# A change to a kernel

A Trainium2 kernel in raw Bass. Each change is traced through the code before it is run; then its result is given, and at the end why.

## The inputs

From the reference program:

~~~python
kernel_name = 'mk_prb_d2_jaxref_r8_95a273'
~~~

The reference program's inputs, by name, type and shape:

~~~text
L0_attn_x: float32 [2, 1024, 256]
L0_attn_W_rvk: float32 [768, 256]
L0_attn_W_out: float32 [256, 256]
L0_attn_time_decay: float32 [256]
L0_attn_time_first: float32 [256]
L0_ffn_Wr: float32 [256, 4]
L0_ffn_br: float32 [4]
L0_ffn_Wg: float32 [4, 256, 1024]
L0_ffn_Wu: float32 [4, 256, 1024]
L0_ffn_Wd: float32 [4, 1024, 256]
L1_attn_block_values: float32 [128, 64, 64, 16]
L1_attn_cols: int32 [128]
L1_attn_rows: int32 [128]
L1_ffn_weight: float32 [256, 256]
L1_ffn_rram_variation: float32 [256, 256]
~~~

## The kernel

This version passes the check below. Parts that the changes do not touch are left out, as marked.

~~~python
from contextlib import ExitStack
import numpy as np
import concourse.bass as bass
from concourse import mybir
F32 = mybir.dt.float32
I32 = mybir.dt.int32
F32R = mybir.dt.float32r
ALU = mybir.AluOpType
ACT = mybir.ActivationFunctionType
AX = mybir.AxisListType
ds = bass.ds
P = 128
BATCH, SEQ, C = 2, 1024, 256
NT = BATCH * SEQ // P
KC = C // P
NE, FF = 4, 1024
KF = FF // P
MT = NT + NE - 1
LOADS = MT + 2
QT = 512
ROUNDS = BATCH * SEQ // QT
NBLK, BS, KS = 128, 64, 16
NROW = SEQ // BS
TAPS = KS // 2
XW = C + KS
SUPERS = 4
MACROS = 2 * SUPERS
BW = KS * BS // 2
MW = 2 * BW
TRASH = MACROS * TAPS * 2
RING = 4
TH_X, TH_W, SC_W = 0.33, 0.2, 0.6
EPS = 1e-5
UNIT = 12
EXPS = 6
STATE = 5
RP = 6
def col_of(i):
    b, half, m = i // 8, (i % 8) // 4, i % 4
    return (2 * half + b) * QT + m * P
def build(nc, x, w_rvk, w_out, decay, first, w_r, b_r, w_g, w_u, w_d, blocks, cols, rows, w_t, rram, out):
    x_v = x.rearrange("(i p) c -> p i c", p=P)
    out_v = out.rearrange("(i p) c -> p i c", p=P)
    slots_x = nc.dram_tensor("slots_x", (LOADS * P, C), F32).ap()
    slots_y = nc.dram_tensor("slots_y", (MT * P, C), F32).ap()
    with ExitStack() as ctx:
        place = {}
        def sb(name, shape, dt=F32):
            place[name] = -(-nc.sbuf_base // 32) * 32
            return ctx.enter_context(nc.sbuf_tensor(name, shape, dt))
        def over(name, base, first_col, cols_):
            return nc.alloc_sbuf_tensor_at(name, [P, cols_], F32R, offset=place[base] + 4 * first_col)[:, :]
        def bank(name):
            return ctx.enter_context(nc.psum_tensor(name, [P, 512], F32))
        def sem(name):
            return ctx.enter_context(nc.semaphore(name))
# ... lines 57 to 64 left out
        at = 0
        def part(cols_):
            nonlocal at
            at += cols_
            assert at <= NE * per_e
            return big[:, at - cols_:at]
        xc = part(NT * XW).rearrange("p (b i u) -> p b i u", b=BATCH, i=NROW // 2)
        yg_at = at
        yg = part(NT * C).rearrange("p (i c) -> p i c", i=NT)
        tr = sb("tr", [P, KC, NT * P])
        acc_cols = MACROS * MW
        acc = sb("acc", [P, acc_cols + MW])
        x_in = big[:, 0:NT * C].rearrange("p (i c) -> p i c", i=NT)
        xn = big[:, per_e:per_e + NT * C].rearrange("p (i c) -> p i c", i=NT)
        acc_runs = acc[:, :].rearrange("p (g o) -> p g o", o=BS)
        acc_slots = acc[:, 0:acc_cols].rearrange("p (g w) -> p g w", g=MACROS)
        ring = sb("ring", [P, RING, BW])
        w2 = [w.rearrange("p (h j m) -> p h j m", h=2, j=TAPS)
              for w in (kvr0[:, :, :, :, :].rearrange("p a c q t -> p (a c q t)")[:, 0:2 * MW],
                        ring[:, :, :].rearrange("p n w -> p (n w)"), acc[:, 0:2 * MW], acc[:, 2 * MW:4 * MW])]
        spare = part(MW).rearrange("p (h j o) -> p h j o", h=2, j=TAPS)
        halved = part(2 * MW).rearrange("p (h j q o) -> p h j q o", h=2, j=TAPS, q=2)
        wk = big[:, NE * per_e:]
        opq = wk[:, per_r:per_r + STATE * (QT + 1)].rearrange("p (a t) -> p a t", a=STATE)
        o0 = per_r + STATE * (QT + 1)
        b1, b2 = (wk[:, o0 + n * QT:o0 + (n + 1) * QT] for n in range(2))
        b3 = opq[:, 1, 1:QT + 1]
        x1 = wk[:, 0:NT * C].rearrange("p (i c) -> p i c", i=NT)
        x1_rows = x1.rearrange("p (b r) c -> p b r c", b=BATCH)
        o1 = NT * C
        wout_sb = wk[:, o1:o1 + KC * C].rearrange("p (k c) -> p k c", k=KC)
        wt_sb = wk[:, o1 + 512:o1 + 1024].rearrange("p (k c) -> p k c", k=KC)
        rr_sb = wk[:, o1 + 1024:o1 + 1536].rearrange("p (k c) -> p k c", k=KC)
# ... lines 98 to 115 left out
        before = th[:, 0, 0:P]
        after = h[:, 0:P]
# ... lines 118 to 135 left out
        srow_i = sb("srow_i", [P, MACROS], I32)
# ... lines 137 to 143 left out
        mv = sb("mv", [P, NT, 2])
        ve = sb("ve", [P, NT])
        eps = sb("eps", [P, 1])
# ... lines 147 to 189 left out
        py = bank("py")
# ... lines 191 to 194 left out
        eight = four + pt + [py, pr]
# ... lines 196 to 240 left out
        s_y = sem("s_y")
# ... lines 242 to 250 left out
        s_l1 = sem("s_l1")
        s_gy = [sem(f"s_gy{n}") for n in range(4)]
        s_zz = sem("s_zz")
        s_at = sem("s_at")
        s_e = sem("s_e")
        s_a1 = sem("s_a1")
        s_v1 = sem("s_v1")
        s_q0 = sem("s_q0")
        s_q2 = sem("s_q2")
        s_q1 = sem("s_q1")
        s_nm = sem("s_nm")
        s_ln = sem("s_ln")
        s_lo = sem("s_lo")
        s_xq = sem("s_xq")
        s_w1 = sem("s_w1")
        s_qt = sem("s_qt")
        s_qe = sem("s_qe")
        s_f = sem("s_f")
        s_fa = sem("s_fa")
        s_z1 = sem("s_z1")
        s_za = sem("s_za")
        s_sd2 = sem("s_sd2")
        s_sm = sem("s_sm")
        s_ws = [sem(f"s_ws{n}") for n in range(SUPERS)]
        s_sp = sem("s_sp")
        s_sv = sem("s_sv")
        s_o = sem("s_o")
        block = ctx.enter_context(nc.Block())
        N_CONST = 19
        WARM_UP = 12
        E3_TURN = 22
        MID = 8
        CHUNKS = 12
        X_TURN = 29
        EXPS_AT = 19
        SCALED_AT = EXPS_AT + 3
        SOFTMAX_AT = 6
        N_SMALL = 7
        def stepper(s):
            count = [0]
            def step(eng, ins):
                ins.then_inc(s, 1)
                count[0] += 1
                eng.wait_ge(s, count[0])
            return step
        E3_TILE = 9
        ROUND_TILES = 4
        LOOP = 2
        TAIL = LOOP + ROUND_TILES * (ROUNDS - 1)
        MAYBE = MT - 2
        def rest(eng, tile_, finish):
            used = eng.value_load(used_i[0:1, 0:1], min_val=NT, max_val=MT)
            def from_(s):
                if s == MT:
                    return finish(s - 1)
                with eng.If(used > s):
                    tile_(s)
                    from_(s + 1)
                with eng.If(used < s + 1):
                    finish(s - 1)
            from_(MAYBE)
        def skip_counts(eng, pairs_):
            for s_, now, _ in pairs_:
                eng.wait_ge(s_, now)
            for s_, _, more in pairs_:
                eng.sem_inc(s_, more)
        @block.sync
        def _(sp):
            def load_x(n):
                sp.dma_start(x_in[:, 4 * n:4 * n + 4, :], x_v[:, 4 * n:4 * n + 4, :]).then_inc(s_x[n], 16)
# ... lines 321 to 336 left out
            sp.dma_start(slots_y[MAYBE * P:MT * P, :].rearrange("(i p) c -> p i c", p=P),
                         zero.unsqueeze(1).to_broadcast([P, MT - MAYBE, C])).then_inc(s_zf, 16)
            def load_part(e, part_):
                w = big[:, e * per_e:(e + 1) * per_e]
                to = (w[:, 0:up_at], w[:, up_at:down_at], w[:, down_at:])[part_]
                from_ = (w_g, w_u, w_d)[part_][e]
                sp.dma_start(to.rearrange("p (k f) -> p k f", k=KF if part_ == 2 else KC),
                             from_.rearrange("(k p) f -> p k f", p=P)).then_inc(s_we[e], 16)
            def load_chunk(e, part_, q):
                w = big[:, e * per_e:(e + 1) * per_e]
                if part_ == 2:
                    to = w[:, down_at + q * 2 * C:down_at + (q + 1) * 2 * C].rearrange("p (k c) -> p k c", k=2)
                    from_ = w_d[e, q * 2 * P:(q + 1) * 2 * P, :].rearrange("(k p) c -> p k c", p=P)
                else:
                    k, at_ = q // 2, q % 2 * (FF // 2)
                    to = w[:, (up_at if part_ else 0) + k * FF + at_:][:, 0:FF // 2]
                    from_ = (w_u if part_ else w_g)[e, k * P:(k + 1) * P, at_:at_ + FF // 2]
                sp.dma_start(to, from_).then_inc(s_we[e], 16)
            def expert_here(e):
                sp.wait_ge(s_we[e], 16 * (CHUNKS if e else 3))
                sp.sem_inc(s_wt, 1)
            for n in range(RING):
# ... lines 359 to 365 left out
            def refill(n, slot):
                sp.wait_ge(s_ba, n - RING + 1)
                one = blocks[n:n + 1] if isinstance(n, int) else blocks[ds(n, 1)]
                sp.dma_start(ring[:, slot, :], one.rearrange("a p w -> p (a w)")).then_inc(s_bk[slot], 16)
            def refills_with(e, first_turn):
                for m in range(CHUNKS):
                    refill(RING * first_turn + m, m % RING)
                    load_chunk(e, m // 4, m % 4)
            def refills(a_, b_):
                with sp.Fori(a_, b_) as i:
                    for n in range(RING):
                        refill(RING * i + n, n)
# ... lines 378 to 393 left out
            for q in range(4):
                refill(RING * X_TURN + q, q)
                sp.dma_start(x1[:, 4 * q:4 * q + 4, :], x_v[:, 4 * q:4 * q + 4, :]).then_inc(s_l1, 16)
            for q, (to, from_) in enumerate(((wout_sb, w_out), (wt_sb, w_t), (rr_sb, rram))):
                refill(RING * X_TURN + RING + q, q)
                sp.dma_start(to, from_.rearrange("(k p) c -> p k c", p=P)).then_inc(s_l1, 16)
            refill(RING * X_TURN + RING + 3, 3)
            refills(X_TURN + 2, full)
            for n in range(full * RING, NBLK):
                refill(n, n % RING)
            sp.wait_ge(s_ba, NBLK)
            for s in range(SUPERS):
                if s == 2:
                    for n in range(2):
                        sp.wait_ge(s_ws[n], 64)
                for half in range(2):
                    for col in range(2):
                        sp.dma_start(w2[s][64 * col:64 * col + 64, half, :, :].rearrange("p j m -> p (j m)"),
                                     acc_slots[64 * half:64 * half + 64, 2 * s + col, :]).then_inc(s_ws[s], 16)
            sp.wait_ge(s_cv, 1)
            many = sp.value_load(pairs_i[0:1, 0:1], min_val=0, max_val=NBLK)
            with sp.If(many > SUPERS):
                sp.wait_ge(s_y, MT)
                with sp.Fori(0, NBLK) as n:
                    sp.wait_ge(s_sp, n + 1)
                    for col in range(2):
                        sp.dma_start(spare[64 * col:64 * col + 64, :, :, :].rearrange("p h j o -> p h (j o)"),
                                     blocks[ds(n, 1)].rearrange("a (h p) w -> (a p) h w", h=2)).then_inc(s_sd2, 16)
            for n in range(NT // 2):
                sp.wait_ge(s_fa, 2 * n + 2)
# ... lines 424 to 426 left out
        def _(g):
            step = stepper(s_k)
            step(g, g.memset(zero, 0.0))
            step(g, g.memset(eps[:, :], EPS))
            step(g, g.memset(ones[:, :], 1.0))
            step(g, g.memset(ident[:, :], 0.0))
# ... lines 433 to 459 left out
            for c in range(KC):
                whole, hi, lo = (w.rearrange("p k (d c n) -> p k d c n", d=3, c=KC)[:, :, :, c, :]
                                 for w in (wrvk_sb, w_hi, w_lo))
                g.tensor_copy(hi, whole).then_inc(s_wh, 1)
                g.wait_ge(s_wh, 2 + c)
                g.tensor_tensor(lo, whole, hi.bitcast(F32), ALU.subtract).then_inc(s_w2, 1)
            g.memset(acc[:, :], 0.0).then_inc(s_az, 1)
            g.wait_ge(s_pi, 1)
            g.wait_ge(s_xo, NT)
            g.wait_ge(s_zf, 32)
            for i in range(NT):
                g.indirect_dma_start(out=slots_x, out_offset=bass.IndirectOffsetOnAxis(ap=pos_i[:, i:i + 1], axis=0),
                                     in_=xn[:, i, :], in_offset=None).then_inc(s_sc, 16)
            g.wait_ge(s_cv, 1)
            g.wait_ge(s_az, 1)
            def add_block(n, place, turn, first_add=False):
                slot = g.value_load(slot_i[0:1, ds(n, 1)], min_val=0, max_val=TRASH)
                g.wait_ge(s_bk[place], 16 * turn)
                if not first_add:
                    g.wait_ge(s_ba, n)
                a = acc_runs[:, ds(slot, TAPS, 2), :]
                g.tensor_tensor(a, a, ring[:, place, :].rearrange("p (j o) -> p j o", j=TAPS), ALU.add)\
                    .then_inc(s_ba, 1)
            for n in range(RING):
                add_block(n, n, 1, first_add=n == 0)
            with g.Fori(1, NBLK // RING) as i:
                for n in range(RING):
                    add_block(RING * i + n, n, i + 1)
            for n in range(NBLK // RING * RING, NBLK):
                add_block(n, n % RING, n // RING + 1)
            g.wait_ge(s_y, MT)
            for n in range(2):
                g.wait_ge(s_ys[n], 16 * ((MT + 1 - n) // 2 + 1))
            for i in range(NT):
                if i == 4:
                    g.memset(xc[:, :, :, 0:KS - 1], 0.0).then_inc(s_zz, 1)
                g.indirect_dma_start(out=yg[:, i, :], out_offset=None, in_=slots_y,
                                     in_offset=bass.IndirectOffsetOnAxis(ap=pos_i[:, i:i + 1], axis=0))\
                    .then_inc(s_gy[i // 4], 16)
        @block.scalar
        def _(a):
            def high(n):
                a.wait_ge(s_tp, n + 1)
                a.activation(x_hi[:, :, col_of(2 * n):col_of(2 * n) + 2 * P].rearrange("p k (t n) -> p k t n", t=2),
                             turned[n % 3][:, :].rearrange("p (t k n) -> p k t n", t=2, k=KC), ACT.Copy)\
                    .then_inc(s_ta, 1)
            def deviation(m):
                a.wait_ge(s_ve, m + 1)
                a.activation(ve[:, 4 * m:4 * m + 4], mv[:, 4 * m:4 * m + 4, 1], ACT.Sqrt, bias=eps[:, 0:1])\
                    .then_inc(s_sd, 1)
            def normal(m):
                a.wait_ge(s_rs, m + 1)
                for i in range(4 * m, 4 * m + 4):
                    a.activation(xn[:, i, :], x_in[:, i, :], ACT.Identity, bias=nmr[:, i:i + 1],
                                 scale=rstd[:, i:i + 1]).then_inc(s_xo, 1)
            a.wait_ge(s_k, 2)
            a.activation(root0[:, :], eps[:, :], ACT.Sqrt).then_inc(s_q2, 1)
            deviation(0)
            normal(0)
            a.wait_ge(s_rw, 16)
            a.activation(wr_2[:, :, 0:NE], wr_sb[:, :, :], ACT.Copy).then_inc(s_wh, 1)
            high(0)
            deviation(1)
# ... lines 523 to 536 left out
            def piece(j, p, src):
                c, kind = p // 3, p % 3
                a.wait_ge(s_rv, RP * j + p + 1)
                dst = (kvr_loop[:, j - 1] if j else kvr0[:, 0])[:, c, kind, :]
                if kind == 2:
                    a.activation(dst, src[:, :], ACT.Tanh, scale=0.5).then_inc(s_re, 1)
                else:
                    a.activation(dst, src[:, :], ACT.Copy).then_inc(s_re, 1)
            def exps(n, c):
                a.wait_ge(s_wk, UNIT * n + 3)
                a.activation(b2, b1, ACT.Relu).then_inc(s_ex, 1)
                a.activation(b3, b1, ACT.Relu, scale=-1.0).then_inc(s_ex, 1)
                a.wait_ge(s_ex, EXPS * n + 1)
                a.activation(opq[:, 4, 1:QT + 1], b2, ACT.Exp, scale=-1.0).then_inc(s_ex, 1)
                a.wait_ge(s_ex, EXPS * n + 2)
                a.activation(fade, b3, ACT.Exp, scale=-1.0).then_inc(s_ex, 1)
                a.activation(gain, b2, ACT.Exp, scale=-1.0, bias=hs[:, 1, c:c + 1]).then_inc(s_ex, 1)
            def scaled(n, c):
                a.wait_ge(s_wk, UNIT * n + 6)
                a.activation(fade, opq[:, 3, 1:QT + 1], ACT.Copy, scale=cab[:, 1, c:c + 1]).then_inc(s_ex, 1)
            def load_slot_tile(s):
                a.dma_start(xs[:, :], slots_x[ds(s * P, P), :]).then_inc(s_xs, 16)
            def slot_tile_out(s, par):
                a.wait_ge(s_xt, s + 1)
                a.activation(xs_t[:, par, :, :], py[:, C:C + KC * P].rearrange("p (k n) -> p k n", k=KC), ACT.Copy)\
                    .then_inc(s_xe, 1)
                load_slot_tile(s + 1)
            def half_t(s, f):
                a.wait_ge(s_tr, 2 * s + f + 1)
                a.activation(h_t[:, 4 * f:4 * f + 4, :], pt[0][:, :].rearrange("p (k n) -> p k n", k=4), ACT.Copy)\
                    .then_inc(s_ht, 1)
            def tanh(s, f):
                a.wait_ge(s_gu, 2 * s + f + 1)
                a.activation(th[:, f, :], pg[f][:, :], ACT.Tanh, scale=0.5).then_inc(s_th, 1)
            def y_out(s, par, reuse):
                a.wait_ge(s_y, s + 1)
                a.wait_ge(s_ys[par], reuse + 16)
                a.activation(y_sb[:, par, :], py[:, 0:C], ACT.Copy).then_inc(s_ye, 1)
                a.wait_ge(s_ye, s + 1)
                a.dma_start(slots_y[ds(s * P, P), :], y_sb[:, par, :]).then_inc(s_ys[par], 16)
            def tile(s, par, unit=None, first_tile=False, stored=None, late=None):
                tanh(s, 0)
                if late:
                    scaled(*late)
                if not first_tile:
                    half_t(s - 1, 1)
                slot_tile_out(s + 1, 1 - par)
                tanh(s, 1)
                if unit:
                    exps(*unit)
                if not first_tile:
                    y_out(s - 1, 1 - par, stored)
                half_t(s, 0)
# ... lines 590 to 604 left out
            def all_tiles(unit):
                tile(0, 0, unit((1, 1)), first_tile=True)
                tile(1, 1, late=unit((1, 1)), stored=0)
                with a.Fori(0, ROUNDS - 1) as it:
                    for jj in range(ROUND_TILES):
                        u = (it * 2 + (2 + jj // 2), jj // 2)
                        tile(it * ROUND_TILES + (LOOP + jj), (LOOP + jj) % 2,
                             unit(u) if jj % 2 == 0 else None, late=unit(u) if jj % 2 else None,
                             stored=(it * 2 + (LOOP + jj - 1) // 2) * 16)
                for s in range(TAIL, MAYBE):
                    tile(s, s % 2, stored=(s - 1) // 2 * 16)
            a.wait_ge(s_zf, 32)
            a.wait_ge(s_pos, 1)
            e9 = a.value_load(eid_i[0:1, E3_TILE:E3_TILE + 1], min_val=0, max_val=NE - 1)
            with a.If(e9 > NE - 2):
                exps(1, 1)
                scaled(1, 1)
                with a.Fori(1, ROUNDS) as j:
                    for c in range(KC):
                        exps(j * 2 + c, c)
                        scaled(j * 2 + c, c)
                all_tiles(lambda u: None)
            with a.If(e9 < NE - 1):
                all_tiles(lambda u: u)
            def finish(s):
                half_t(s, 1)
                y_out(s, s % 2, s // 2 * 16)
                m = MT - 1 - s
                if m:
                    skip_counts(a, [(s_th, 2 * s + 2, 2 * m), (s_xe, s + 2, m), (s_ht, 2 * s + 2, 2 * m),
                                    (s_ye, s + 1, m)])
                    for q in range(s + 1, MT):
                        a.sem_inc(s_ys[q % 2], 16)
            rest(a, lambda s: tile(s, s % 2, stored=(s - 1) // 2 * 16), finish)
            a.activation(ve[:, 0:1], ve[:, 0:1], ACT.Sqrt).then_inc(s_q0, 1)
            def root(m):
                a.wait_ge(s_v1, m + 1)
                a.activation(ve[:, 4 * m:4 * m + 4], ve[:, 4 * m:4 * m + 4], ACT.Sqrt).then_inc(s_q1, 1)
            for m in range(4):
                root(m)
                a.wait_ge(s_nm, m + 1)
                for i in (4 * m + 2, 4 * m + 3):
                    a.activation(xc[:, i // 8, i % 8, KS - 1:KS - 1 + C], x1[:, i, :], ACT.Identity,
                                 bias=nmr[:, i:i + 1], scale=rstd[:, i:i + 1]).then_inc(s_lo, 1)
            for i in range(NT):
                a.wait_ge(s_qt, i + 1)
                a.activation(xqt_r[:, :, col_of(i):col_of(i) + P],
                             four[i % 2][:, 0:KC * P].rearrange("p (k n) -> p k n", k=KC), ACT.Copy).then_inc(s_qe, 1)
        @block.tensor
        def _(t):
            t.wait_ge(s_k, 7)
            def stay_warm(n):
                for _ in range(n):
                    t.matmul(pr[:, 0:P], ident[:, :], ident[:, :], start=True, stop=True)
            stay_warm(WARM_UP)
            def turn_pair(n):
                t.wait_ge(s_xo, 2 * n + 2)
                if n >= 3:
                    t.wait_ge(s_ta, n - 2)
                    t.wait_ge(s_tv, n - 2)
                for tt in range(2):
                    for k in range(KC):
                        q = (tt * KC + k) * P
                        mm = t.transpose(turned[n % 3][:, q:q + P], xn[:, 2 * n + tt, k * P:(k + 1) * P], ident[:, :])
                mm.then_inc(s_tp, 1)
            def piece(j, p, dst):
                c, kind = p // 3, p % 3
                w0 = (2 - kind) * C + c * P
                parts = [(w, src, k) for k in range(KC) for w, src in ((w_hi, x_hi), (w_lo, x_hi), (w_hi, x_lo))]
                for n, (w, src, k) in enumerate(parts):
                    mm = t.matmul(dst[:, :], w[:, k, w0:w0 + P], src[:, k, j * QT:(j + 1) * QT],
                                  start=(n == 0), stop=(n == len(parts) - 1))
                mm.then_inc(s_rv, 1)
            def logits(m, half):
                t.wait_ge(s_ta, 2 * m + half + 1)
                t.wait_ge(s_tv, 2 * m + half + 1)
                for i in range(4 * m + 2 * half, 4 * m + 2 * half + 2):
                    for q, (src, k) in enumerate((src, k) for src in (x_hi, x_lo) for k in range(KC)):
                        mm = t.matmul(py[:, 2 * NE * i:2 * NE * i + 2 * NE], src[:, k, col_of(i):col_of(i) + P],
                                      wr_2[:, k, :], start=(q == 0), stop=(q == 2 * KC - 1))
                if half:
                    mm.then_inc(s_lg, 1)
            def pieces(q0, q1):
                for q in range(q0, q1):
                    if q >= 5:
                        t.wait_ge(s_re, q - 4)
                    else:
                        t.wait_ge(s_w2, 1 + q // 3)
                        t.wait_ge(s_ta, 7 if q == 4 else 2)
                        t.wait_ge(s_tv, 7 if q == 4 else 2)
                    piece(q // RP, q % RP, ring_banks[q % 5])
            turn_pair(0)
# ... lines 697 to 735 left out
            def gate_up(s, par, f, e):
                for dst, w_at in ((pg[f], 0), (pu[f], up_at)):
                    for k in range(KC):
                        mm = t.matmul(dst[:, :], xs_t[:, par, k, :],
                                      big[:, ds(e * per_e + (w_at + k * FF + 512 * f), 512)],
                                      start=(k == 0), stop=(k == KC - 1))
                mm.then_inc(s_gu, 1)
            def turn_h(s, f, first_half=False):
                t.wait_ge(s_h, 2 * s + f + 1)
                if not first_half:
                    t.wait_ge(s_ht, 2 * s + f)
                for k in range(4):
                    q = 4 * f + k
                    mm = t.transpose(pt[0][:, k * P:(k + 1) * P], h[:, q * P:(q + 1) * P], ident[:, :])
                mm.then_inc(s_tr, 1)
            def turn_slots(s, py_free=None):
                t.wait_ge(s_xs, 16 * (s + 1))
                if py_free is not None:
                    t.wait_ge(s_ye, py_free)
                for k in range(KC):
                    mm = t.transpose(py[:, C + k * P:C + (k + 1) * P], xs[:, k * P:(k + 1) * P], ident[:, :])
                mm.then_inc(s_xt, 1)
            def down(s, after_turn=0):
                e = t.value_load(eid_i[0:1, ds(s, 1)], min_val=0, max_val=NE - 1)
                t.wait_ge(s_ht, 2 * s + 2)
                t.wait_ge(s_ye, s)
                t.wait_ge(s_xe, s + 2 + after_turn)
                for k in range(KF):
                    mm = t.matmul(py[:, 0:C], h_t[:, k, :], big[:, ds(e * per_e + (down_at + k * C), C)],
                                  start=(k == 0), stop=(k == KF - 1))
                mm.then_inc(s_y, 1)
            def tile(s, par, first_tile=False, py_free=None):
                e = t.value_load(eid_i[0:1, ds(s, 1)], min_val=0, max_val=NE - 1)
                t.wait_ge(s_wt, e + 1)
                t.wait_ge(s_xe, s + 1)
                if not first_tile:
                    t.wait_ge(s_h, 2 * s - 1)
                gate_up(s, par, 0, e)
                if not first_tile:
                    turn_h(s - 1, 1)
                turn_slots(s + 1, py_free)
                if not first_tile:
                    t.wait_ge(s_h, 2 * s)
                gate_up(s, par, 1, e)
                if first_tile:
                    t.wait_ge(s_re, RP * ROUNDS)
                else:
                    down(s - 1, after_turn=1)
                turn_h(s, 0, first_half=first_tile)
            t.wait_ge(s_pos, 1)
            t.wait_ge(s_cv, 1)
            t.wait_ge(s_re, RP * ROUNDS)
            turn_slots(0)
            tile(0, 0, first_tile=True)
            tile(1, 1)
            with t.Fori(0, ROUNDS - 1) as it:
                for jj in range(ROUND_TILES):
                    tile(it * ROUND_TILES + (LOOP + jj), (LOOP + jj) % 2, py_free=it * ROUND_TILES + (LOOP + jj - 1))
            for s in range(TAIL, MAYBE):
                tile(s, s % 2, py_free=s - 1)
            def attend(i):
                t.matmul(eight[i // 2][:, C * (i % 2):C * (i % 2) + C], ident[:, :], x1[:, i, :],
                         start=True, stop=False)
                for k in range(KC):
                    mm = t.matmul(eight[i // 2][:, C * (i % 2):C * (i % 2) + C], tr[:, k, col_of(i):col_of(i) + P], wout_sb[:, k, :],
                                  start=False, stop=(k == KC - 1))
                mm.then_inc(s_at, 1)
            def finish(s):
                t.wait_ge(s_l1, 16 * 7)
                t.wait_ge(s_wk, UNIT * 2 * ROUNDS)
                t.wait_ge(s_h, 2 * s + 1)
                attend(0)
                attend(1)
                turn_h(s, 1)
                attend(2)
                attend(3)
                down(s)
                for i in range(4, MID):
                    attend(i)
                m = MT - 1 - s
                if m:
                    skip_counts(t, [(s_xt, s + 2, m), (s_gu, 2 * s + 2, 2 * m), (s_tr, 2 * s + 2, 2 * m), (s_y, s + 1, m)])
            rest(t, lambda s: tile(s, s % 2, py_free=s - 1), finish)
            for i in range(MID, NT):
                if i == 8:
                    t.wait_ge(s_ht, 2 * MT)
                if i == 12:
                    t.wait_ge(s_ye, MT)
                    t.wait_ge(s_xe, MT + 1)
                attend(i)
            def dense(i):
                t.wait_ge(s_qe, i + 1)
                if i >= 2:
                    t.wait_ge(s_fa, i - 1)
                dst = four[2 + i % 2][:, 0:C]
                parts = [(k, w) for k in range(KC) for w in (wt_hi, wt_lo)]
                for n, (k, w) in enumerate(parts):
                    mm = t.matmul(dst, xqt_r[:, k, col_of(i):col_of(i) + P],
                                  w[:, k, :], start=(n == 0), stop=(n == 2 * KC - 1))
                mm.then_inc(s_f, 1)
            t.wait_ge(s_zz, 1)
            t.wait_ge(s_ba, NBLK)
            cols_of = [t.value_load(scol_i[0:1, s:s + 1], min_val=0, max_val=NROW // 2 - 1) for s in range(SUPERS)]
            for b in range(BATCH):
                t.wait_ge(s_ln, (b + 1) * NT // 4)
                t.wait_ge(s_lo, (b + 1) * NT // 4)
                t.wait_ge(s_a1, (b + 1) * NT // 2)
                for s in range(SUPERS):
                    t.wait_ge(s_ws[s], 64)
                    c = cols_of[s]
                    for tap in range(KS):
                        mm = t.matmul(eight[SUPERS * b + s][:, 0:C], w2[s][:, tap % 2, tap // 2, :],
                                      xc[:, b, ds(c, 1), tap:tap + C].rearrange("p a u -> p (a u)"),
                                      start=(tap == 0), stop=(tap == KS - 1))
                    mm.then_inc(s_z1, 1)
            many = t.value_load(pairs_i[0:1, 0:1], min_val=0, max_val=NBLK)
            with t.If(many > SUPERS):
                t.wait_ge(s_za, 2 * SUPERS)
                t.sem_inc(s_sp, 1)
                with t.Fori(0, NBLK) as n:
                    c = t.value_load(cp_i[0:1, ds(n, 1)], min_val=0, max_val=NROW // 2 - 1)
                    t.wait_ge(s_sm, n * 2 + 2)
                    t.wait_ge(s_sv, n + 1)
                    for tap in range(KS):
                        mm = t.matmul(pt[0][:, :].rearrange("p (b u) -> p b u", b=BATCH),
                                      halved[:, tap % 2, tap // 2, :, :].rearrange("p q o -> p (q o)"),
                                      xc[:, :, ds(c, 1), tap:tap + C].rearrange("p b a u -> p b (a u)"),
                                      start=(tap == 0), stop=(tap == KS - 1))
                    mm.then_inc(s_sp, 1)
            t.wait_ge(s_w1, 1)
            t.wait_ge(s_za, SUPERS)
            for i in range(NT):
                t.wait_ge(s_xq, i // 8 + 1)
                if i >= 2:
                    t.wait_ge(s_qe, i - 1)
                for k in range(KC):
                    mm = t.transpose(four[i % 2][:, k * P:(k + 1) * P], xq[:, i, k * P:(k + 1) * P], ident[:, :])
                mm.then_inc(s_qt, 1)
                if i:
                    dense(i - 1)
            dense(NT - 1)
        @block.vector
        def _(v):
            step = stepper(s_p)
            def moments(m):
                own = range(4 * m, 4 * m + 4)
                v.wait_ge(s_x[m], 16)
                for i in own:
                    ins = v.bn_stats(stats[:, i, :], x_in[:, i, :])
                step(v, ins)
                for i in own:
                    ins = v.bn_aggr(mv[:, i, :], stats[:, i, :])
                ins.then_inc(s_ve, 1)
            def scales(m):
                own = slice(4 * m, 4 * m + 4)
                v.wait_ge(s_sd, m + 1)
                step(v, v.reciprocal(rstd[:, own], ve[:, own]))
                v.scalar_tensor_tensor(out=nmr[:, own], in0=mv[:, own, 0], scalar=-1.0, in1=rstd[:, own],
                                       op0=ALU.mult, op1=ALU.mult).then_inc(s_rs, 1)
            def low(n):
                v.wait_ge(s_ta, n + 1)
                own = slice(col_of(2 * n), col_of(2 * n) + 2 * P)
                v.tensor_tensor(x_lo[:, :, own].rearrange("p k (t n) -> p k t n", t=2),
                                turned[n % 3][:, :].rearrange("p (t k n) -> p k t n", t=2, k=KC),
                                x_hi[:, :, own].bitcast(F32).rearrange("p k (t n) -> p k t n", t=2),
                                ALU.subtract).then_inc(s_tv, 1)
            moments(0)
            scales(0)
# ... lines 904 to 925 left out
            v.scalar_tensor_tensor(out=oh.rearrange(flat), in0=hits, scalar=1.0, in1=oh.rearrange(flat),
                                   op0=ALU.is_equal, op1=ALU.mult).then_inc(s_oh, 1)
            v.tensor_tensor(lg, lg, mx.unsqueeze(2).to_broadcast([P, NT, NE]), ALU.subtract).then_inc(s_sub, 1)
            v.wait_ge(s_cn, 1)
            step(v, v.tensor_tensor_scan(incl.rearrange("p e i -> p (e i)"), new_expert, py[:, 192:256], 0.0,
# ... lines 931 to 965 left out
            step(v, v.tensor_scalar(firstc, seenc, 0.0, None, ALU.is_equal))
            v.tensor_scalar(first_b, ones[:, :], firstc, None, ALU.mult).then_inc(s_fb, 1)
            step(v, v.tensor_tensor(tmp, same, iota_r, ALU.mult))
            step(v, v.tensor_reduce(fidx, tmp, AX.X, ALU.max))
# ... lines 970 to 995 left out
            step(v, v.tensor_tensor(hs[:, 0, :], wv[:, :], uv[:, :], ALU.add))
            v.tensor_scalar(hs[:, 1, :], hs[:, 0, :], 0.0, None, ALU.min).then_inc(s_hs, 1)
            v.wait_ge(s_hs, 1)
            v.tensor_scalar(hs[:, 0, :], hs[:, 0, :], -1.0, 0.0, ALU.mult, ALU.min).then_inc(s_hs, 1)
# ... lines 1000 to 1041 left out
            def act_half(s, f):
                v.wait_ge(s_th, 2 * s + f + 1)
                v.scalar_tensor_tensor(out=th[:, f, :], in0=th[:, f, :], scalar=1.0, in1=pu[f][:, :],
                                       op0=ALU.add, op1=ALU.mult).then_inc(s_ha, 1)
                v.wait_ge(s_ha, 2 * s + f + 1)
                v.scalar_tensor_tensor(out=h[:, 512 * f:512 * f + 512], in0=pg[f][:, :], scalar=0.5,
                                       in1=th[:, f, :], op0=ALU.mult, op1=ALU.mult).then_inc(s_h, 1)
            def tile(s, unit=None, part_a=None, part_b=None, j_static=False):
                act_half(s, 0)
                if unit:
                    wkv(*unit, part_a, j_static)
                act_half(s, 1)
                if unit:
                    wkv(*unit, part_b, j_static)
            PARTS = [((0, 3), (3, 6)), ((6, 9), (9, UNIT))]
            wkv(0, 0, 0, (0, UNIT), j_static=True)
            def all_tiles(unit):
                for s in range(LOOP):
                    tile(s, unit((1, 0, 1)), *PARTS[s], j_static=True)
                with v.Fori(0, ROUNDS - 1) as it:
                    for jj in range(ROUND_TILES):
                        tile(it * ROUND_TILES + (LOOP + jj), unit((it * 2 + (2 + jj // 2), it + 1, jj // 2)), *PARTS[jj % 2])
                for s in range(TAIL, MAYBE):
                    tile(s)
            e9 = v.value_load(eid_i[0:1, E3_TILE:E3_TILE + 1], min_val=0, max_val=NE - 1)
            with v.If(e9 > NE - 2):
                wkv(1, 0, 1, (0, UNIT), j_static=True)
                with v.Fori(1, ROUNDS) as j:
                    for c in range(KC):
                        wkv(j * 2 + c, j, c, (0, UNIT))
                all_tiles(lambda u: None)
            with v.If(e9 < NE - 1):
                all_tiles(lambda u: u)
            def finish(s):
                m = MT - 1 - s
                if m:
                    skip_counts(v, [(s_ha, 2 * s + 2, 2 * m), (s_h, 2 * s + 2, 2 * m)])
            rest(v, tile, finish)
            step = stepper(s_e)
            v.wait_ge(s_l1, 16 * 7)
            pos_w, neg_w = th[:, 0, :].rearrange("p (k c) -> p k c", k=KC), th[:, 1, :].rearrange("p (k c) -> p k c", k=KC)
            step(v, v.tensor_scalar(pos_w, wt_sb, TH_W, SC_W, ALU.is_gt, ALU.mult))
            step(v, v.tensor_scalar(neg_w, wt_sb, -TH_W, -SC_W, ALU.is_lt, ALU.mult))
            step(v, v.tensor_tensor(pos_w, pos_w, neg_w, ALU.add))
            step(v, v.tensor_tensor(pos_w, pos_w, rr_sb, ALU.add))
            step(v, v.tensor_scalar(wt_hi, pos_w, -0.5, None, ALU.mult))
            v.scalar_tensor_tensor(out=wt_lo, in0=pos_w, scalar=-0.5, in1=wt_hi.bitcast(F32), op0=ALU.mult,
                                   op1=ALU.subtract).then_inc(s_w1, 1)
            v.wait_ge(s_q0, 1)
            def sums_of(m):
                v.wait_ge(s_gy[m], 64)
                v.wait_ge(s_at, 4 * m + 4)
                own = range(4 * m, 4 * m + 4)
                for i in own:
                    v.scalar_tensor_tensor(out=x1[:, i, :], in0=yg[:, i, :], scalar=top_w[:, i:i + 1],
                                           in1=eight[i // 2][:, C * (i % 2):C * (i % 2) + C],
                                           op0=ALU.mult, op1=ALU.add).then_inc(s_a1, 1)
                v.wait_ge(s_a1, 4 * m + 4)
                for i in own:
                    ins = v.bn_stats(stats[:, i, :], x1[:, i, :])
                step(v, ins)
                for i in own:
                    ins = v.bn_aggr(mv[:, i, :], stats[:, i, :])
                step(v, ins)
                v.tensor_scalar(ve[:, 4 * m:4 * m + 4], mv[:, 4 * m:4 * m + 4, 1], EPS, None, ALU.add).then_inc(s_v1, 1)
            def normalise(m):
                v.wait_ge(s_q1, m + 1)
                own = slice(4 * m, 4 * m + 4)
                step(v, v.reciprocal(rstd[:, own], ve[:, own]))
                v.scalar_tensor_tensor(out=nmr[:, own], in0=mv[:, own, 0], scalar=-1.0, in1=rstd[:, own],
                                       op0=ALU.mult, op1=ALU.mult).then_inc(s_nm, 1)
                for i in (4 * m, 4 * m + 1):
                    v.tensor_scalar(xc[:, i // 8, i % 8, KS - 1:KS - 1 + C], x1[:, i, :], mv[:, i, 0:1],
                                    rstd[:, i:i + 1], ALU.subtract, ALU.mult).then_inc(s_ln, 1)
            for m in range(4):
                sums_of(m)
                normalise(m)
            v.wait_ge(s_ln, NT // 2)
            def quantise(b):
                v.wait_ge(s_lo, 4 * b + 4)
                src = xc[:, b, :, KS - 1:KS - 1 + C]
                dst = xq[:, 8 * b:8 * b + 8, :]
                step(v, v.tensor_scalar(dst, src, TH_X, None, ALU.is_gt))
                v.scalar_tensor_tensor(out=dst, in0=src, scalar=-TH_X, in1=dst, op0=ALU.is_lt,
                                       op1=ALU.subtract).then_inc(s_xq, 1)
            quantise(0)
            def conv_sums(b):
                for s in range(SUPERS):
                    r = v.value_load(srow_i[0:1, s:s + 1], min_val=0, max_val=NROW // 2 - 1)
                    v.wait_ge(s_z1, b * SUPERS + s + 1)
                    if b or s:
                        v.wait_ge(s_za, b * SUPERS + s)
                    rows_ = x1_rows[:, b, ds(r, 1), :].rearrange("p a c -> p (a c)")
                    v.tensor_tensor(rows_, rows_, eight[SUPERS * b + s][:, 0:C], ALU.add).then_inc(s_za, 1)
            conv_sums(0)
            quantise(1)
            conv_sums(1)
            v.wait_ge(s_za, 2 * SUPERS)
            many = v.value_load(pairs_i[0:1, 0:1], min_val=0, max_val=NBLK)
            with v.If(many > SUPERS):
                v.sem_inc(s_sv, 1)
                with v.Fori(0, NBLK) as n:
                    v.wait_ge(s_sd2, n * 32 + 32)
                    for q in range(2):
                        v.tensor_scalar(halved[:, :, :, q, :], spare[:, :, :, :], own_half[:, ds(n, 1)], None, ALU.mult)\
                            .then_inc(s_sm, 1)
                    r = v.value_load(rows_i[0:1, ds(n, 1)], min_val=0, max_val=NROW // 2 - 1)
                    v.wait_ge(s_sp, n + 2)
                    v.wait_ge(s_sv, n + 1)
                    rows_ = x1_rows[:, :, ds(r, 1), :].rearrange("p b a c -> p b (a c)")
                    v.scalar_tensor_tensor(out=rows_, in0=pt[0][:, :].rearrange("p (b u) -> p b u", b=BATCH),
                                           scalar=spill[:, ds(n, 1)], in1=rows_, op0=ALU.mult, op1=ALU.add)\
                        .then_inc(s_sv, 1)
                v.wait_ge(s_sv, NBLK + 1)
# ... lines 1156 to 1158 left out
def kernel(**inputs):
# ... lines 1160 to 1162 left out
    def chunks(v):
        return v.reshape(KC, P).T
# ... lines 1165 to 1184 left out
    args = {k: nc.dram_tensor(k, v.shape, mybir.dt.from_np(v.dtype), kind="ExternalInput").ap()
            for k, v in arrays.items()}
    out = nc.dram_tensor("out", (BATCH * SEQ, C), F32, kind="ExternalOutput").ap()
# ... lines 1188 to 1191 left out
~~~

## The check

Each version is built for the chip and then run in the instruction-level simulator with its race detector on. The run must end, and the outputs must be finite and agree with the reference within bounds. A version can fail by a data race, a semaphore race, a deadlock, NaN or inf, wrong values, a read of memory that it has not written, or a refusal by the build. The simulator fills memory that was never written with NaN and refuses most reads of bytes that still belong to an earlier tile. The race detector takes semaphore waits and drains, with what follows from them, as order. Queue order serves between TensorE's matmuls and transposes, except in the row-tile case below; on another engine it does not order a compute instruction's write after an earlier compute instruction's read, whatever the distance. It also counts as data races, when nothing orders them, two engines on one PSUM bank and 32-partition quadrant, reads included; two matmuls from different row tiles of one tiling mode into one bank and quadrant; and two Pool instructions in which different Q7 cores both read or both write the same 16 partitions, the cores being counted from each operand's start partition. A wait on an engine's compute instruction covers its earlier compute instructions. Most reads of SBUF or PSUM bytes last written under another tensor's name are refused, padding included.

## Change 1, to the kernel above

~~~diff
--- before.py
+++ after.py
@@ -23,6 +23,8 @@
 NROW = SEQ // BS
 TAPS = KS // 2
 XW = C + KS
+HW = XW // 2
+HC = C // 2
 SUPERS = 4
 MACROS = 2 * SUPERS
 BW = KS * BS // 2
@@ -82,6 +84,8 @@
         w2 = [w.rearrange("p (h j m) -> p h j m", h=2, j=TAPS)
               for w in (kvr0[:, :, :, :, :].rearrange("p a c q t -> p (a c q t)")[:, 0:2 * MW],
                         ring[:, :, :].rearrange("p n w -> p (n w)"), acc[:, 0:2 * MW], acc[:, 2 * MW:4 * MW])]
+        xd = part(BATCH * (NROW // 2) * 3 * HW).rearrange("p (b i q k) -> p b i q k", b=BATCH, i=NROW // 2, q=3)
+        w_sum = part((SUPERS - 1) * MW).rearrange("p (s j m) -> p s j m", s=SUPERS - 1, j=TAPS)
         spare = part(MW).rearrange("p (h j o) -> p h j o", h=2, j=TAPS)
         halved = part(2 * MW).rearrange("p (h j q o) -> p h j q o", h=2, j=TAPS, q=2)
         wk = big[:, NE * per_e:]
@@ -270,6 +274,9 @@
         s_z1 = sem("s_z1")
         s_za = sem("s_za")
         s_sd2 = sem("s_sd2")
+        s_wsum = sem("s_wsum")
+        s_xd = sem("s_xd")
+        s_xo2 = sem("s_xo2")
         s_sm = sem("s_sm")
         s_ws = [sem(f"s_ws{n}") for n in range(SUPERS)]
         s_sp = sem("s_sp")
@@ -406,6 +413,7 @@
                 if s == 2:
                     for n in range(2):
                         sp.wait_ge(s_ws[n], 64)
+                    sp.wait_ge(s_gy[3], 64)
                 for half in range(2):
                     for col in range(2):
                         sp.dma_start(w2[s][64 * col:64 * col + 64, half, :, :].rearrange("p j m -> p (j m)"),
@@ -488,11 +496,10 @@
             for n in range(NBLK // RING * RING, NBLK):
                 add_block(n, n % RING, n // RING + 1)
             g.wait_ge(s_y, MT)
+            g.memset(xc[:, :, :, 0:KS - 1], 0.0).then_inc(s_zz, 1)
             for n in range(2):
                 g.wait_ge(s_ys[n], 16 * ((MT + 1 - n) // 2 + 1))
             for i in range(NT):
-                if i == 4:
-                    g.memset(xc[:, :, :, 0:KS - 1], 0.0).then_inc(s_zz, 1)
                 g.indirect_dma_start(out=yg[:, i, :], out_offset=None, in_=slots_y,
                                      in_offset=bass.IndirectOffsetOnAxis(ap=pos_i[:, i:i + 1], axis=0))\
                     .then_inc(s_gy[i // 4], 16)
@@ -639,13 +646,19 @@
             a.activation(ve[:, 0:1], ve[:, 0:1], ACT.Sqrt).then_inc(s_q0, 1)
             def root(m):
                 a.wait_ge(s_v1, m + 1)
-                a.activation(ve[:, 4 * m:4 * m + 4], ve[:, 4 * m:4 * m + 4], ACT.Sqrt).then_inc(s_q1, 1)
+                a.activation(ve[:, 4 * m:4 * m + 4], mv[:, 4 * m:4 * m + 4, 1], ACT.Sqrt, bias=eps[:, 0:1])\
+                    .then_inc(s_q1, 1)
             for m in range(4):
                 root(m)
                 a.wait_ge(s_nm, m + 1)
                 for i in (4 * m + 2, 4 * m + 3):
                     a.activation(xc[:, i // 8, i % 8, KS - 1:KS - 1 + C], x1[:, i, :], ACT.Identity,
                                  bias=nmr[:, i:i + 1], scale=rstd[:, i:i + 1]).then_inc(s_lo, 1)
+            a.wait_ge(s_zz, 1)
+            for b in range(BATCH):
+                a.wait_ge(s_ln, (b + 1) * NT // 4)
+                a.wait_ge(s_lo, (b + 1) * NT // 4)
+                a.activation(xd[:, b, :, 2, 0:HW - 1], xc[:, b, :, 1:XW - 1:2], ACT.Copy).then_inc(s_xo2, 1)
             for i in range(NT):
                 a.wait_ge(s_qt, i + 1)
                 a.activation(xqt_r[:, :, col_of(i):col_of(i) + P],
@@ -793,28 +806,33 @@
                     tile(it * ROUND_TILES + (LOOP + jj), (LOOP + jj) % 2, py_free=it * ROUND_TILES + (LOOP + jj - 1))
             for s in range(TAIL, MAYBE):
                 tile(s, s % 2, py_free=s - 1)
-            def attend(i):
+            def attend_x(i):
                 t.matmul(eight[i // 2][:, C * (i % 2):C * (i % 2) + C], ident[:, :], x1[:, i, :],
                          start=True, stop=False)
+            def attend_t(i):
                 for k in range(KC):
                     mm = t.matmul(eight[i // 2][:, C * (i % 2):C * (i % 2) + C], tr[:, k, col_of(i):col_of(i) + P], wout_sb[:, k, :],
                                   start=False, stop=(k == KC - 1))
                 mm.then_inc(s_at, 1)
+            def attend(i):
+                attend_x(i)
+                attend_t(i)
             def finish(s):
                 t.wait_ge(s_l1, 16 * 7)
                 t.wait_ge(s_wk, UNIT * 2 * ROUNDS)
                 t.wait_ge(s_h, 2 * s + 1)
                 attend(0)
-                attend(1)
                 turn_h(s, 1)
-                attend(2)
-                attend(3)
+                attend_x(1)
+                attend_x(2)
                 down(s)
-                for i in range(4, MID):
-                    attend(i)
+                attend_t(1)
+                attend_t(2)
                 m = MT - 1 - s
                 if m:
                     skip_counts(t, [(s_xt, s + 2, m), (s_gu, 2 * s + 2, 2 * m), (s_tr, 2 * s + 2, 2 * m), (s_y, s + 1, m)])
+                for i in range(3, MID):
+                    attend(i)
             rest(t, lambda s: tile(s, s % 2, py_free=s - 1), finish)
             for i in range(MID, NT):
                 if i == 8:
@@ -836,18 +854,32 @@
             t.wait_ge(s_zz, 1)
             t.wait_ge(s_ba, NBLK)
             cols_of = [t.value_load(scol_i[0:1, s:s + 1], min_val=0, max_val=NROW // 2 - 1) for s in range(SUPERS)]
+            def whole(b, s):
+                for tap in range(KS):
+                    mm = t.matmul(eight[s][:, C * b:C * b + C], w2[s][:, tap % 2, tap // 2, :],
+                                  xc[:, b, ds(cols_of[s], 1), tap:tap + C].rearrange("p a u -> p (a u)"),
+                                  start=(tap == 0), stop=(tap == KS - 1))
+                mm.then_inc(s_z1, 1)
+            def half_length(out_, w, s, plane):
+                for j in range(TAPS):
+                    mm = t.matmul(out_, w[:, j, :],
+                                  xd[:, :, ds(cols_of[s], 1), plane, j:j + HC].rearrange("p b a u -> p b (a u)"),
+                                  start=(j == 0), stop=(j == TAPS - 1))
+                mm.then_inc(s_z1, 1)
+            t.wait_ge(s_ws[0], 64)
             for b in range(BATCH):
                 t.wait_ge(s_ln, (b + 1) * NT // 4)
                 t.wait_ge(s_lo, (b + 1) * NT // 4)
                 t.wait_ge(s_a1, (b + 1) * NT // 2)
-                for s in range(SUPERS):
-                    t.wait_ge(s_ws[s], 64)
-                    c = cols_of[s]
-                    for tap in range(KS):
-                        mm = t.matmul(eight[SUPERS * b + s][:, 0:C], w2[s][:, tap % 2, tap // 2, :],
-                                      xc[:, b, ds(c, 1), tap:tap + C].rearrange("p a u -> p (a u)"),
-                                      start=(tap == 0), stop=(tap == KS - 1))
-                    mm.then_inc(s_z1, 1)
+                whole(b, 0)
+            t.wait_ge(s_xo2, BATCH)
+            for s in range(1, SUPERS):
+                t.wait_ge(s_wsum, s)
+                half_length(eight[2 * s][:, 0:C].rearrange("p (b u) -> p b u", b=BATCH), w_sum[:, s - 1], s, 2)
+                t.wait_ge(s_xd, 2 * BATCH)
+                for q in range(2):
+                    half_length(eight[2 * s - 1][:, C * q:C * q + C].rearrange("p (b u) -> p b u", b=BATCH),
+                                w2[s][:, q, :, :], s, q)
             many = t.value_load(pairs_i[0:1, 0:1], min_val=0, max_val=NBLK)
             with t.If(many > SUPERS):
                 t.wait_ge(s_za, 2 * SUPERS)
@@ -863,7 +895,7 @@
                                       start=(tap == 0), stop=(tap == KS - 1))
                     mm.then_inc(s_sp, 1)
             t.wait_ge(s_w1, 1)
-            t.wait_ge(s_za, SUPERS)
+            t.wait_ge(s_za, 2 + 2 * (SUPERS - 2))
             for i in range(NT):
                 t.wait_ge(s_xq, i // 8 + 1)
                 if i >= 2:
@@ -1088,6 +1120,11 @@
             v.scalar_tensor_tensor(out=wt_lo, in0=pos_w, scalar=-0.5, in1=wt_hi.bitcast(F32), op0=ALU.mult,
                                    op1=ALU.subtract).then_inc(s_w1, 1)
             v.wait_ge(s_q0, 1)
+            def weight_sum(s):
+                v.wait_ge(s_ws[s], 64)
+                v.tensor_tensor(w_sum[:, s - 1], w2[s][:, 0, :, :], w2[s][:, 1, :, :], ALU.add).then_inc(s_wsum, 1)
+            v.wait_ge(s_y, MT)
+            weight_sum(1)
             def sums_of(m):
                 v.wait_ge(s_gy[m], 64)
                 v.wait_ge(s_at, 4 * m + 4)
@@ -1102,8 +1139,8 @@
                 step(v, ins)
                 for i in own:
                     ins = v.bn_aggr(mv[:, i, :], stats[:, i, :])
-                step(v, ins)
-                v.tensor_scalar(ve[:, 4 * m:4 * m + 4], mv[:, 4 * m:4 * m + 4, 1], EPS, None, ALU.add).then_inc(s_v1, 1)
+                ins.then_inc(s_v1, 1)
+                v.wait_ge(s_v1, m + 1)
             def normalise(m):
                 v.wait_ge(s_q1, m + 1)
                 own = slice(4 * m, 4 * m + 4)
@@ -1117,6 +1154,14 @@
                 sums_of(m)
                 normalise(m)
             v.wait_ge(s_ln, NT // 2)
+            v.wait_ge(s_zz, 1)
+            for b in range(BATCH):
+                v.wait_ge(s_lo, 4 * b + 4)
+                evens, odds, nexts = (xc[:, b, :, n:n + XW - 2:2] for n in range(3))
+                for q, own in enumerate((evens, nexts)):
+                    v.tensor_tensor(xd[:, b, :, q, 0:HW - 1], own, odds, ALU.subtract).then_inc(s_xd, 1)
+            for s in range(2, SUPERS):
+                weight_sum(s)
             def quantise(b):
                 v.wait_ge(s_lo, 4 * b + 4)
                 src = xc[:, b, :, KS - 1:KS - 1 + C]
@@ -1125,17 +1170,33 @@
                 v.scalar_tensor_tensor(out=dst, in0=src, scalar=-TH_X, in1=dst, op0=ALU.is_lt,
                                        op1=ALU.subtract).then_inc(s_xq, 1)
             quantise(0)
-            def conv_sums(b):
-                for s in range(SUPERS):
-                    r = v.value_load(srow_i[0:1, s:s + 1], min_val=0, max_val=NROW // 2 - 1)
-                    v.wait_ge(s_z1, b * SUPERS + s + 1)
-                    if b or s:
-                        v.wait_ge(s_za, b * SUPERS + s)
-                    rows_ = x1_rows[:, b, ds(r, 1), :].rearrange("p a c -> p (a c)")
-                    v.tensor_tensor(rows_, rows_, eight[SUPERS * b + s][:, 0:C], ALU.add).then_inc(s_za, 1)
-            conv_sums(0)
+            conv_at = [v.value_load(srow_i[0:1, s:s + 1], min_val=0, max_val=NROW // 2 - 1) for s in range(SUPERS)]
+            def whole_sum(b):
+                v.wait_ge(s_z1, b + 1)
+                if b:
+                    v.wait_ge(s_za, b)
+                rows_ = x1_rows[:, b, ds(conv_at[0], 1), :].rearrange("p a c -> p (a c)")
+                v.tensor_tensor(rows_, rows_, eight[0][:, C * b:C * b + C], ALU.add).then_inc(s_za, 1)
+            def half_sums(s):
+                rows_ = x1_rows[:, :, ds(conv_at[s], 1), :].rearrange("p b a (m q) -> p q b (a m)", q=2)
+                n = 2 + 3 * (s - 1)
+                both = eight[2 * s][:, 0:C].rearrange("p (b m) -> p b m", b=BATCH)
+                v.wait_ge(s_z1, n + 1)
+                v.wait_ge(s_za, 2 * s)
+                for q in range(2):
+                    ins = v.tensor_tensor(rows_[:, q], rows_[:, q], both, ALU.add)
+                ins.then_inc(s_za, 1)
+                v.wait_ge(s_z1, n + 3)
+                v.wait_ge(s_za, 2 * s + 1)
+                for q in range(2):
+                    ins = v.tensor_tensor(rows_[:, q], rows_[:, q],
+                                          eight[2 * s - 1][:, C * q:C * q + C].rearrange("p (b m) -> p b m", b=BATCH), ALU.add)
+                ins.then_inc(s_za, 1)
+            whole_sum(0)
             quantise(1)
-            conv_sums(1)
+            whole_sum(1)
+            for s in range(1, SUPERS):
+                half_sums(s)
             v.wait_ge(s_za, 2 * SUPERS)
             many = v.value_load(pairs_i[0:1, 0:1], min_val=0, max_val=NBLK)
             with v.If(many > SUPERS):
~~~

### Trace

1. The hunks in order.
- Constants: HW = 136, HC = 128.
- Buffers: `xd` takes 2·8·3·136 = 6528 columns of `big` and `w_sum` takes 3·1024 = 3072. `spare` and `halved` move up.
- Semaphores: `s_wsum`, `s_xd`, `s_xo2` are new.
- SP: before super 2 there is an added wait `s_gy[3] >= 64`.
- Pool: the memset of `xc` columns 0:15 moves ahead of the `s_ys` waits and of all gathers.
- ScalarE: `root` reads `mv` with bias `eps`; plane 2 of `xd` is written, with `s_xo2`.
- TensorE `finish`: `attend` is split in two, and `skip_counts` comes before attends 3..7.
- TensorE convolution: `whole` for super 0 into `eight[0]`, both batches; `half_length` for supers 1..3 into `eight[1..6]`. The dense phase waits `s_za >= 6`.
- VectorE: `weight_sum`, one `bn_aggr` step replaced by `s_v1`, `xd` planes 0 and 1, `whole_sum`, `half_sums`.

2. Space. xc 4352, yg 4096, xd 6528, w_sum 3072, spare 1024, halved 2048 sum to 21120 columns. `per_e` is at least gate 2048 + up 2048 + down 2048 = 6144, so the limit is 24576 and the assertion holds. What unprinted lines put at `yg_at` is left out; yg itself does not move.

3. Are all `xd` elements read also written? evens is 0:270:2 (0..268), odds 1:271:2 (1..269), nexts 2:272:2 (2..270): 135 elements each, into 0:135. ScalarE copies 1:271:2, also 135. The last tap reads `j:j+HC` = 7:135. Column 271 of `xc`, never written, is not touched. Columns 0..14 come from the memset, and both writers of `xd` wait `s_zz`. Nothing unwritten is read.

4. Is the arithmetic right? With E, O, N the even, odd and next samples, y[2m] = (w0+w1)·O + w0·(E−O), and y[2m+1] = (w0+w1)·O + w1·(N−O). Plane 0 pairs with `w2[s][:, 0]`, plane 1 with `w2[s][:, 1]`, plane 2 with `w_sum`; `(m q)` sends q=0 to even outputs. The identity holds.

5. The SP wait: could it deadlock? `s_gy[3]` needs Pool's gathers, hence `s_y` at MT and `s_ys`. TensorE's `finish` needs `s_l1 = 112`, issued earlier on SP. Supers 0 and 1 are issued before the new wait, so `weight_sum(1)` gets `s_ws[1]`. No cycle.

6. The Pool memset writes columns in expert 0's region. `g.wait_ge(s_y, MT)` stands before it, and `skip_counts` raises `s_y` only after `s_y >= s+1`. Every read of the experts has then finished. `w_sum` lies at 14976..18047, in expert 2, and VectorE also waits `s_y >= MT`.

7. `finish`: attend(0) completes in `eight[0]` columns 0:256. `attend_x(1)` starts a group in 256:512, clearing the bank's bits after group 0 ended. `attend_x(2)` opens its group in `eight[1]`, another bank. `attend_t(1)` and `attend_t(2)` close them before attend(3) starts. By the has_written rule in the Trainium skill's PSUM page, two open groups never share a bank here. `turn_h(s, 1)` first waits `s_h` 2s+2, so the remaining gate/up readers are done before `attend_x(2)`.

8. `root`: ScalarE's q0 activation reads and writes `ve[:, 0:1]`, and root(0) writes it again. VectorE waits `s_q0` before any `s_v1`, and ScalarE waits `s_v1`, which orders the pair. `mv` is complete at `s_v1 = m+1`, because the increment sits on the last `bn_aggr`. `eps` was set long before. Adding EPS as bias gives the same square root.

9. The convolution banks. Before, batch b and super s used `eight[4b+s]`, so each product had its own bank. Now `whole(b, 0)` writes `eight[s][:, C * b:C * b + C]` with s = 0: batch 0 in columns 0:256 and batch 1 in 256:512 of the same 2 KiB bank, all four quadrants.
The reader of batch 0 is `eight[0][:, C * b:C * b + C]` in `whole_sum(0)`, after `v.wait_ge(s_z1, b + 1)`, that is `s_z1 >= 1`. What holds TensorE's `whole(1, 0)` away from that read, or that read until it is done?
- TensorE for b=1 waits `s_ln >= 8`, `s_lo >= 8`, `s_a1 >= 16`. VectorE gives its part in normalise(3) and sums_of(3), before its `xd` work, weight sums, quantise(0) and `whole_sum(0)`. There is no `s_za` wait, so the matmuls are not ordered after the read.
- VectorE passes at `s_z1 = 1`, which is `whole(0, 0)`'s last matmul. Batch 1's last matmul brings 2, and that is awaited only in `whole_sum(1)`.

10. Is there another path from `whole(1, 0)` to `whole_sum(0)`? In between VectorE waits `s_zz` (Pool), `s_lo` (ScalarE), `s_ws[2]` and `s_ws[3]` (SP), and its own steps. SP's gate on those is `s_ba`, `s_ws[0]`, `s_ws[1]` and `s_gy[3]`, none of which is raised by a matmul after `whole(0, 0)`. ScalarE's `s_lo` follows `s_nm`. No path exists. Sixteen matmuls on `eight[0]` and one VectorE read of `eight[0]` are unordered. The Trainium skill's PSUM page treats disjoint columns of one bank and quadrant as colliding, and the check counts them too.

11. `half_sums`: s=1 gives n=2, common product at `s_z1` 3 in `eight[2]`, and both q products in `eight[1]` by 5, awaited as n+3. s=3: n=8, waits 9 and 11. The later PE writes go to other banks, so these waits protect the pairs; only `whole_sum(0)` lacks the equivalent. `s_za` counts 2+2+2+2 = 8. Dense waits 6, covering banks 0 to 4 of `eight`, while `four` is 0 to 3. Fine.

12. Weighing. Space, indices, algebra, deadlock and accumulation groups close. The fault left is the unordered bank access between `whole(1, 0)` and `whole_sum(0)`. Timing may separate them, as VectorE has much to do first, but a detector that takes waits and drains, not timing, as order should report it. Forecast: a data race on bank `eight[0]`.

Verdict before the run: it fails with a data race (chance of passing: 6 in 100).

### Result

The version failed with a data race.

~~~text
PsumBankConflict: PSUM bank conflict (core 0): DVE READ(pg0) and the earlier PE WRITE(pg0) both use PSUM bank 0, partitions 0-31, and nothing orders them: the earlier instruction is PE instruction #817 and engine DVE is only synchronized with PE instructions through #801.
Prior Instruction I-4438 :  PE Matmult out=[dt.float32@pg0_set+256:[[512, 128], [1, 256]]] in=[dt.float32@big_set:R[PE_tmp_4436][[31237, 128], [1, 256]], dt.float32@kvr0_set+1920:[[3072, 128], [1, 128]]] start_tensor_calc=False stop_tensor_calc=True tile_size=(128, 128) tile_position=(0, 0)  update:S[s_z1]++1
Current Instruction I-6485 : DVE TensorTensor out=[dt.float32@big_set:R[DVE_tmp_6492][[31237, 128], [1, 256]]] in=[dt.float32@big_set:R[DVE_tmp_6492][[31237, 128], [1, 256]], dt.float32@pg0_set:[[512, 128], [1, 256]]] op=AluOpType.add  update:S[s_za]++1
~~~

## Trying a fix

Steps 9 and 10 found this. The DVE read I-6485 is `whole_sum(0)`; the PE write I-4438 at pg0+256 is the last matmul of `whole(1, 0)`. DVE is synchronized through #801, not #817. The read has to wait until both batches' products have finished.

~~~diff
--- before.py
+++ after.py
@@ -1173,5 +1173,5 @@
             conv_at = [v.value_load(srow_i[0:1, s:s + 1], min_val=0, max_val=NROW // 2 - 1) for s in range(SUPERS)]
             def whole_sum(b):
-                v.wait_ge(s_z1, b + 1)
+                v.wait_ge(s_z1, BATCH)
                 if b:
                     v.wait_ge(s_za, b)
~~~

Both sums now wait for `s_z1` at 2, which covers every matmul on `eight[0]`; the next writer there is held by `s_za >= 6`. No cycle arises: `whole(1, 0)` needs only `s_ws[0]`, `s_ln`, `s_lo` and `s_a1`, all given without `whole_sum(0)`. The products of supers 1 to 3 have banks whose readers wait for all their writers. The remaining risk is a fault in left-out lines or tolerances hidden so far. Chance of passing: 87 in 100.

The patched version passed the check.

The run confirms that holding `whole_sum(0)` until `s_z1` reaches 2 clears the check; the patched version was not run on a chip. The patch cures the fault and keeps the packed bank, but gives up any overlap of that sum with `whole(1, 0)`. A wait of TensorE on `s_za` before batch 1 would be another place. The forecast's "needs only `s_ws[0]`, `s_ln`, `s_lo` and `s_a1`" leaves out `s_zz` and `s_ba`, both awaited earlier by TensorE.

## Why change 1 failed

The rule is one PSUM bank and quadrant, disjoint columns included: the check counts two engines there, reads included, and the Trainium skill's PSUM page says that disjoint columns collide. Before the change `eight[SUPERS * b + s]` gave each product a bank of its own.

On a chip, overlapping accesses would raise `PSUM_COLLISION` and could corrupt the read. VectorE has subtractions, weight sums and a quantise before it, so whether they overlap there is not known.

The trace in hindsight. The forecast before the first run was right. Steps 9 and 10 decided it, and both hold. The recounts agree: 21120 columns in all, 135 elements per `xd` plane, `w_sum` at 14976 to 18047, `s_z1` waits 3, 5, 9 and 11 for supers 1 and 3, and `s_za` 6 covering banks 0 to 4 of `eight`. Step 2 took only a lower bound of 6144 for `per_e`, whose line is left out. The patched version keeps the `xd`, `w_sum`, `finish` and SP-wait changes and passes, which supports steps 3 to 8 and 11.

To carry over. When a change packs two products that had separate PSUM banks into halves of one bank, check that the first half's reader waits for the second half's last matmul, or that the second half's matmuls wait for that reader.
